# A separate raw-weight buffer shared with the count-lookup scratch, earlier weight loads for both layers, and a split output store

A Trainium2 kernel in raw Bass, reviewed for correctness before it was run.

## The reference

~~~python
import numpy as np
import jax
import jax.numpy as jnp
def _softmax(x, axis=-1):
    return jax.nn.softmax(x, axis=axis)
def _gelu(x):
    return jax.nn.gelu(x, approximate=True)
def _silu(x):
    return jax.nn.silu(x)
def _sigmoid(x):
    return jax.nn.sigmoid(x)
def _layernorm(x, axis=-1, eps=1e-05):
    m = jnp.mean(x, axis=axis, keepdims=True)
    v = jnp.var(x, axis=axis, keepdims=True)
    return (x - m) / jnp.sqrt(v + eps)
def _scatter_add(tgt, idx, src, axis=0):
    return tgt.at[idx].add(src)
def _segment_sum(src, seg, n):
    return jax.ops.segment_sum(src, seg, n)
kernel_name = 'mk_gnn_preln_d2_gnn_r8_53c5c5'
def setup_inputs(seed: int=0):
    np.random.seed(seed)
    _w = jnp.asarray
    def _rec_inputs():
        import jax
        import jax.numpy as jnp
        _gk = jax.random.key(seed)
        x = -0.000202 + 1 * jax.random.normal(jax.random.fold_in(_gk, 1), (12500, 64), jnp.float32)
        _s = jax.random.randint(jax.random.fold_in(_gk, 2), (200000,), 0, 12500, jnp.int32)
        _d = jax.random.randint(jax.random.fold_in(_gk, 3), (200000,), 0, 12500, jnp.int32)
        _loop = jnp.arange(12500, dtype=jnp.int32)
        src = jnp.concatenate([_s, _d, _loop])
        dst = jnp.concatenate([_d, _s, _loop])
        _o = jnp.argsort(dst, stable=True)
        src = src[_o]
        dst = dst[_o]
        edge_type_65 = jax.random.randint(jax.random.fold_in(_gk, 13), (412500,), 0, 65, jnp.int32)
        return (x, src, dst, edge_type_65)
    x, src, dst, edge_type_65 = _rec_inputs()
    def _L0_gnn_setup():
        import jax, jax.numpy as jnp
        import numpy as np
        N_SRC = 12500
        N_DST = 12500
        N_EDGES = 200000
        D = 64
        key = jax.random.key(seed)
        k1, k2, k3 = jax.random.split(key, 3)
        src_emb = jax.random.normal(k1, (N_SRC, D), dtype=jnp.float32)
        edge_src = jax.random.randint(k2, (N_EDGES,), 0, N_SRC, dtype=jnp.int64)
        edge_dst = jax.random.randint(k3, (N_EDGES,), 0, N_DST, dtype=jnp.int64)
        return {'src_emb': src_emb, 'edge_src': edge_src, 'edge_dst': edge_dst, 'n_dst': N_DST}
    _L0_gnn_all = _L0_gnn_setup()
    _L0_gnn_in = {k: v for k, v in _L0_gnn_all.items() if k in ()}
    del _L0_gnn_all
    def _L1_gnn_setup():
        import jax, jax.numpy as jnp
        import numpy as np
        N, E, D, R, L = (6250, 75000, 64, 65, 2)
        def _rgcn_conv(x, src, dst, edge_type, W_r, W_root, b):
            n, d = x.shape
            r = W_r.shape[0]
            seg = dst * r + edge_type
            msg = x[src]
            agg = jax.ops.segment_sum(msg, seg, num_segments=n * r).reshape(n, r, d)
            cnt = jax.ops.segment_sum(jnp.ones((msg.shape[0],), x.dtype), seg, num_segments=n * r).reshape(n, r, 1)
            mean = agg / jnp.maximum(cnt, 1.0)
            out = jnp.einsum('nrd,rdk->nk', mean, W_r)
            return out + x @ W_root + b
        key = jax.random.key(seed)
        ks = jax.random.split(key, 10)
        x = jax.random.normal(ks[0], (N, D), dtype=jnp.float32)
        edge_index = jax.random.randint(ks[1], (2, E), 0, N, dtype=jnp.int64)
        edge_type = jax.random.randint(ks[2], (E,), 0, R, dtype=jnp.int64)
        s = 1.0 / np.sqrt(D)
        W = jax.random.normal(ks[3], (L, R, D, D), dtype=jnp.float32) * s
        root = jax.random.normal(ks[4], (L, D, D), dtype=jnp.float32) * s
        bias = jax.random.normal(ks[5], (L, D), dtype=jnp.float32) * 0.01
        res_W = jax.random.normal(ks[6], (L, D, D), dtype=jnp.float32) * s
        res_b = jax.random.normal(ks[7], (L, D), dtype=jnp.float32) * 0.01
        return {'x': x, 'edge_index': edge_index, 'edge_type': edge_type, 'W': W, 'root': root, 'bias': bias, 'res_W': res_W, 'res_b': res_b}
    _L1_gnn_all = _L1_gnn_setup()
    _L1_gnn_in = {k: v for k, v in _L1_gnn_all.items() if k in ('W', 'root', 'bias', 'res_W', 'res_b')}
    del _L1_gnn_all
    return {'x': x, 'src': src, 'dst': dst, 'edge_type_65': edge_type_65, 'L1_gnn_W': _L1_gnn_in['W'], 'L1_gnn_root': _L1_gnn_in['root'], 'L1_gnn_bias': _L1_gnn_in['bias'], 'L1_gnn_res_W': _L1_gnn_in['res_W'], 'L1_gnn_res_b': _L1_gnn_in['res_b']}
def reference(x, src, dst, edge_type_65, L1_gnn_W, L1_gnn_root, L1_gnn_bias, L1_gnn_res_W, L1_gnn_res_b):
    import jax
    import jax.numpy as jnp
    def _L0_gnn_ref(src_emb, edge_src, edge_dst, n_dst):
        import jax, jax.numpy as jnp
        import numpy as np
        N_SRC = 12500
        N_DST = 12500
        N_EDGES = 200000
        D = 64
        n_src = src_emb.shape[0]
        ones = jnp.ones(edge_src.shape[0], dtype=src_emb.dtype)
        out_deg = jax.ops.segment_sum(ones, edge_src, num_segments=n_src)
        in_deg = jax.ops.segment_sum(ones, edge_dst, num_segments=n_dst)
        src_norm = jnp.clip(out_deg, 1.0) ** (-0.5)
        dst_norm = jnp.clip(in_deg, 1.0) ** (-0.5)
        h_src = src_emb * src_norm[:, None]
        msgs = h_src[edge_src]
        agg = jax.ops.segment_sum(msgs, edge_dst, num_segments=n_dst)
        return agg * dst_norm[:, None]
    def _L1_gnn_ref(x, edge_index, edge_type, W, root, bias, res_W, res_b):
        import jax, jax.numpy as jnp
        import numpy as np
        N, E, D, R, L = (6250, 75000, 64, 65, 2)
        def _rgcn_conv(x, src, dst, edge_type, W_r, W_root, b):
            n, d = x.shape
            r = W_r.shape[0]
            seg = dst * r + edge_type
            msg = x[src]
            agg = jax.ops.segment_sum(msg, seg, num_segments=n * r).reshape(n, r, d)
            cnt = jax.ops.segment_sum(jnp.ones((msg.shape[0],), x.dtype), seg, num_segments=n * r).reshape(n, r, 1)
            mean = agg / jnp.maximum(cnt, 1.0)
            out = jnp.einsum('nrd,rdk->nk', mean, W_r)
            return out + x @ W_root + b
        src, dst = (edge_index[0], edge_index[1])
        h = x
        for l in range(W.shape[0]):
            conv = _rgcn_conv(h, src, dst, edge_type, W[l], root[l], bias[l])
            conv = jax.nn.relu(conv)
            res = jax.nn.relu(h @ res_W[l] + res_b[l])
            h = conv + res
        return h
    edge_index = jnp.stack([src, dst])
    h = jnp.maximum(_layernorm(x, axis=-1), 0.0)
    x = x + _L0_gnn_ref(h, src, dst, 12500)
    h = jnp.maximum(_layernorm(x, axis=-1), 0.0)
    x = x + _L1_gnn_ref(h, edge_index, edge_type_65, L1_gnn_W, L1_gnn_root, L1_gnn_bias, L1_gnn_res_W, L1_gnn_res_b)
    return x
_drawn_inputs = setup_inputs
def setup_inputs(seed=0):
    import zlib
    import numpy as np
    out = dict(_drawn_inputs(seed))
    spreads = {}
    factors = {'L1_gnn_bias': 8.0, 'L1_gnn_res_b': 23.448}
    for name, (base, spread) in spreads.items():
        noise = np.random.default_rng([zlib.crc32(name.encode()), seed]).standard_normal(out[name].shape)
        drawn = base * np.exp(spread * noise) if base else spread * noise
        out[name] = jnp.asarray(drawn.astype(out[name].dtype))
    for name, factor in factors.items():
        out[name] = (out[name] * factor).astype(out[name].dtype)
    return out
~~~

## The kernel before

This version passed the check below.

Parts that the change does not touch are left out, as marked.

~~~python
import concourse.bass as bass
from concourse import mybir
from contextlib import ExitStack
P = 128
class Chain:
    def __init__(self, eng, sem):
        self.eng, self.sem, self.n, self.base = eng, sem, 0, 0
    def __call__(self, ins, wait_alone=None):
        self.n += 1
        ins.then_inc(self.sem, 1)
        if wait_alone:
            wait_alone(self.eng, self.sem, self.base + self.n)
        else:
            self.eng.wait_ge(self.sem, self.base + self.n)
    def enter(self, i, per):
        self.before, self.per = self.n, per
        self.base, self.n = i * per + self.before, 0
    def leave(self, rounds):
        assert self.n == self.per, (self.n, self.per)
        self.base, self.n = 0, self.before + rounds * self.per
def gnn_kernel(nc, N, E, R, D, x, src, dst, etype, W, root, bias, res_W, res_b,
               tile_base, iota_row, part_col, ident_in, step_diff, out):
    f32, bf16, i32 = mybir.dt.float32, mybir.dt.bfloat16, mybir.dt.int32
    ALU, ACT, AX = mybir.AluOpType, mybir.ActivationFunctionType, mybir.AxisListType
    NB = -(-N // P)
    S = NB
    T = -(-E // (P * S))
    J = 3
    K = T // J
    HALF = (T + 1) // 2
    SIGNS = 4
    ET = S * T
    FULL = E // P
    REST = E - FULL * P
    CH = -(-(ET + T) // P)
    ETP = CH * P
    GW = D + R
    RX = R + 2
    YW = RX * D
    BANK = 512
    YC = -(-YW // BANK)
    SG = 3
    YG = -(-YC // SG)
    EPS = 1e-5
    assert T == J * K and S % 2 == 0 and NB * P * RX < 1 << 24
    ctx = ExitStack()
    with ctx:
        def sb(name, shape, dt):
            return ctx.enter_context(nc.sbuf_tensor(name, shape, dt))
        def pb(name):
            return ctx.enter_context(nc.psum_tensor(name, [P, BANK], f32))
        def sem(name):
            return ctx.enter_context(nc.semaphore(name))
        h0_table = nc.dram_tensor("h0_table", [NB * P, D], f32, kind="Internal").ap()
        y_table = [nc.dram_tensor(f"y_table{l}", [(NB + 1) * P * RX, D], f32, kind="Internal").ap()
                   for l in range(2)]
        rel_row = nc.dram_tensor("rel_row", [CH * P, P], bf16, kind="Internal").ap()
        dump = nc.dram_tensor("dump", [P, 2, 16], f32, kind="Internal").ap()
        y_rows = [t.rearrange("(n r) d -> n (r d)", r=RX) for t in y_table]
        x_sb = sb("x_sb", [P, NB + 1, D], f32)
        src_i = sb("src_i", [P, ETP], i32)
        dst_rel = sb("dst_rel", [P, ETP], bf16)
        type_b = sb("type_b", [P, ETP], bf16)
        w_sb = sb("w_sb", [P, ETP], f32)
        counts_row = sb("counts_row", [P, (NB + 3) * 2 * R], bf16)
        counts = counts_row[:, :].rearrange("p (b a r) -> p b a r", a=2, r=R)
        rows = sb("rows", [P, J, K, GW], f32)
        onehot = sb("onehot", [P, 2, K, 2 * P], f32)
        onehot_t = sb("onehot_t", [P, 2, K * P], bf16)
        rel_b = sb("rel_b", [P, 2, K * P], bf16)
        type_oh = sb("type_oh", [P, K, R], f32)
        ystage = sb("ystage", [P, 2, SG * BANK], f32)
        w_parts = sb("w_parts", [P, 3, YW], bf16)
        brow = sb("brow", [1, 3 * D], f32)
        ones = sb("ones", [1, P], f32)
        idx_st = sb("idx_st", [P, J, K], i32)
        iota = sb("iota", [P, 2 * P], bf16)
        iota_f = sb("iota_f", [P, 2 * P], f32)
        pcol = sb("pcol", [P, 2], f32)
        tbase = sb("tbase", [P, CH], f32)
        ident = sb("ident", [P, P], f32)
        zeros = sb("zeros", [P, GW], f32)
        eps = sb("eps", [P, 1], f32)
        rr = sb("rr", [P, 2, 2 * D], f32)
        h = sb("h", [P, D], f32)
        h_rest = sb("h_rest", [P, D], f32)
        h_parts = sb("h_parts", [P, 2, 2, D], bf16)
        hT = sb("hT", [P, 2, P], bf16)
        ident_b = sb("ident_b", [P, P], bf16)
        cnt = sb("cnt", [P, R], f32)
        step_cnt = sb("step_cnt", [P, 2, 3, 2, R], bf16)
        win_cnt = sb("win_cnt", [P, 1], f32)
        ones_col = sb("ones_col", [P, 1], f32)
        flag = sb("flag", [1, 1], i32)
        edge_cnt = sb("edge_cnt", [P, K], f32)
        agg = sb("agg", [P, D], f32)
        stats = sb("stats", [P, 6], f32)
        mv = sb("mv", [P, 2], f32)
        col = sb("col", [P, 4], f32)
        nrm = sb("nrm", [P, 4, NB + 1], f32)
        def flat(t):
            return t[:, :, :].rearrange("p a b -> p (a b)") if len(t.shape) == 3 \
                else t[:, :, :, :].rearrange("p a b c -> p (a b c)")
        raw_src = flat(onehot)[:, 0:ETP].bitcast(i32)
        flat_counts = counts_row[:, :].bitcast(f32)
        raw_dst = flat_counts[:, 0:ETP].bitcast(i32)
        w_raw = flat(onehot)[:, 0:YW]
        raw_type = w_sb[:, :].bitcast(i32)
        f_src, f_dst, f_type = (flat(onehot)[:, 0:ETP], flat_counts[:, 0:ETP], w_sb[:, :])
        rel_raw = flat(rows)[:, 0:ETP // 2].bitcast(bf16)
        in_win = flat(rows)[:, ETP // 2:ETP].bitcast(bf16)
        src_lo = w_sb[:, 0:ET].bitcast(bf16).rearrange("p (t b) -> p t b", b=2)
        src_hi = flat(w_parts).bitcast(f32)[:, 0:ET].bitcast(bf16).rearrange("p (t b) -> p t b", b=2)
        lo_half = flat(w_parts).bitcast(f32)[:, ET:ET + ET // K * SIGNS]
        signs_sb = flat(rows)[:, ETP:ETP + NB]
        diff = flat(rows)[:, ETP + P:ETP + 2 * P]
        hist_oh = flat(ystage).bitcast(bf16)[:, 0:4 * K * P].rearrange("p (a k n) -> p a k n", a=2, k=K)
        xc = flat_counts[:, 0:(NB + 1) * D].rearrange("p (b d) -> p b d", d=D)
        HB = (NB + 2) // 2
        sq = flat(onehot)[:, 0:HB * D].rearrange("p (b d) -> p b d", d=D)
        g_at = [YW]
        def g_buf(n):
            g_at[0] += n
            return flat(onehot)[:, g_at[0] - n:g_at[0]]
        g_eq, g_dup, g_below, g_target_b = (g_buf(P) for _ in range(4))
        g_rows, g_old, g_new, g_block = (g_buf(D + 1) for _ in range(4))
        g_target, g_rank, g_cnt = (g_buf(1) for _ in range(3))
        g_edge, g_idx = g_buf(3).bitcast(i32), g_buf(3).bitcast(i32)
        TILES = FULL + (1 if REST else 0)
        BEYOND = 1 << 23
        FAR = 1 << 22
        sums_table = [None] + [nc.dram_tensor(f"sums_table{l}", [(NB + 1) * P, D + 1], f32, kind="Internal").ap()
                               for l in range(3)]
        pair_table = nc.dram_tensor("pair_table", [(NB + 1) * P * R, 1], f32, kind="Internal").ap()
        block_ps = [pb(f"block_ps{i}") for i in range(2)]
        y_ps = [pb(f"y_ps{i}") for i in range(2)]
        t_ps = ctx.enter_context(nc.psum_tensor("t_ps", [P, 2 * BANK], bf16))
        look_ps = [pb(f"look_ps{i}") for i in range(2)]
# ... lines 139 to 178 left out
        keys_ready = sem("keys_ready")
        w_loaded = [sem(f"w_loaded{l}") for l in range(2)]
        w_ready = [sem(f"w_ready{l}") for l in range(2)]
        passed = sem("passed")
        out_saved = sem("out_saved")
        gathered = [[sem(f"gathered{l}{j}") for j in range(J)] for l in range(3)]
        idx_staged = [sem(f"idx_staged{l}") for l in range(3)]
# ... lines 186 to 189 left out
        block_read = [sem(f"block_read{l}") for l in range(3)]
        h_ready = [sem(f"h_ready{l}") for l in range(3)]
        hT_done = [sem(f"hT_done{l}") for l in range(2)]
        hT_ready = [sem(f"hT_ready{l}") for l in range(2)]
# ... lines 194 to 201 left out
        look_read = sem("look_read")
        block = ctx.enter_context(nc.Block())
        N_CONST = 5
        XF = N // P
        XR = N - XF * P
        EVAC = 4
        TG = -(-CH // EVAC)
        def y_cols(c):
            return min(BANK, YW - c * BANK)
        def group_cols(g):
            return min(SG * BANK, YW - g * SG * BANK)
        Y_AFTER = ((), (0, 1), range(2, YG))
        def wait_alone(eng, sem, value):
            eng.wait_ge(sem, value)
            eng.sem_inc(passed, 1)
        @block.sync
        def _(sp):
            for to, of in ((iota_f, iota_row), (pcol, part_col), (tbase, tile_base), (ident, ident_in),
                           (diff, step_diff)):
                sp.dma_start(to if to is diff else to[:, :], of).then_inc(loaded["consts"], 16)
            sp.wait_ge(fill, 5)
            for name, raw, of in (("type", raw_type, etype), ("dst", raw_dst, dst), ("src", raw_src, src)):
                v = raw.rearrange("p (c e) -> p c e", e=P)
                c0 = FULL // P
                r0 = FULL - c0 * P
                sp.dma_start(v[:, 0:c0, :], of[0:c0 * P * P].rearrange("(c p e) -> p c e", p=P, e=P))\
                  .then_inc(loaded[name], 16)
                sp.dma_start(v[0:r0, c0, :], of[c0 * P * P:FULL * P].rearrange("(p e) -> p e", e=P))\
                  .then_inc(loaded[name], 16)
                sp.dma_start(v[r0:r0 + 1, c0, 0:REST], of[FULL * P:E].rearrange("(p e) -> p e", p=1))\
                  .then_inc(loaded[name], 16)
            sp.dma_start(x_sb[:, 1:XF + 1, :], x[0:XF * P, :].rearrange("(b p) d -> p b d", p=P))\
              .then_inc(loaded["x"], 16)
            sp.dma_start(x_sb[0:XR, XF + 1, :], x[XF * P:N, :]).then_inc(loaded["x"], 16)
            def load_weights(l):
                wv = w_raw.rearrange("d (r k) -> d r k", k=D)
                for half in (0, D):
                    sp.dma_start(wv[half:half + D, 0:R, :], W[l].rearrange("r d k -> d r k"))\
                      .then_inc(w_loaded[l], 16)
                    sp.dma_start(wv[half:half + D, R, :], root[l]).then_inc(w_loaded[l], 16)
                    sp.dma_start(wv[half:half + D, R + 1, :], res_W[l]).then_inc(w_loaded[l], 16)
                sp.dma_start(brow[:, D:2 * D], bias[l:l + 1, :]).then_inc(w_loaded[l], 16)
                sp.dma_start(brow[:, 2 * D:3 * D], res_b[l:l + 1, :]).then_inc(w_loaded[l], 16)
            sp.wait_ge(raw_f, 2)
            sp.dma_start(rel_row.rearrange("(c p) e -> p c e", p=P),
                         rel_raw.rearrange("p (c e) -> p c e", e=P)).then_inc(rel_saved, 16)
            sp.wait_ge(h0_ready, 1)
            sp.dma_start(h0_table.rearrange("(b p) d -> p b d", p=P), xc[:, 1:NB + 1, :])\
              .then_inc(h0_saved, 16)
            load_weights(0)
            def load_rr(l, s, par):
                sp.dma_start(rr[:, par, :], y_rows[l - 1][bass.ds(s * P, P), R * D:YW])\
                  .then_inc(rr_loaded[l][par], 16)
            def load_rel(m, slot):
                if isinstance(m, int):
                    of = rel_row[m * K:(m + 1) * K, :]
                else:
                    of = rel_row[bass.ds(m * K, K), :]
                sp.dma_start(rel_b[:, slot, :],
                             of.rearrange("k e -> (k e)").partition_broadcast(P))\
                  .then_inc(relb_loaded[slot], 16)
            def save_y(l, s, u):
                for g in range(YG):
                    slot = (YG * u + g) % 2
                    wait_alone(sp, y_read[l], s * YC + min(g * SG + SG, YC) + 1)
                    sp.dma_start(y_rows[l][bass.ds(s * P, P), g * SG * BANK:g * SG * BANK + group_cols(g)],
                                 ystage[:, slot, 0:group_cols(g)]).then_inc(y_saved[l][slot], 16)
            def all_y_saved(l):
                n = YG * (S + 1)
                for slot in range(2):
                    sp.wait_ge(y_saved[l][slot], 16 * ((n + 1 - slot) // 2 + 1))
            sp.wait_ge(flag_ready, 1)
            in_windows = sp.value_load(flag[0:1, 0:1], min_val=0, max_val=1)
            with sp.If(in_windows == 1):
                for l in range(3):
                    if l < 2:
                        for slot in range(2):
                            sp.dma_start(dump[:, slot, :], ystage[:, slot, 0:16]).then_inc(y_saved[l][slot], 16)
                    if l >= 1:
                        all_y_saved(l - 1)
                        if l == 1:
                            load_weights(1)
                        sp.dma_start(rr[:, 0, :], y_rows[l - 1][0:P, R * D:YW]).then_inc(rr_loaded[l][0], 16)
                    if l == 1:
                        sp.wait_ge(rel_saved, 16)
                        for m in range(2):
                            load_rel(m, m)
                    with sp.Fori(0, S // 2) as i:
                        for u in range(2):
                            s = i * 2 + u
                            if l == 1:
                                for d in range(2, 2 + J):
                                    sp.wait_ge(oht_ready, s * J + d - 1)
                                    load_rel(s * J + d, (J * u + d) % 2)
                            if l >= 1:
                                sp.wait_ge(h_ready[l], s + 1)
                                load_rr(l, s + 1, 1 - u)
                            if l < 2:
                                save_y(l, s, u)
                    if l < 2:
                        save_y(l, S, S % 2)
            with sp.Else():
                for kind in range(4):
# ... lines 305 to 311 left out
                for kind in range(4):
# ... lines 313 to 331 left out
                    if l >= 1:
                        sp.dma_start(rr[:, 0, :], y_rows[l - 1][0:P, R * D:YW]).then_inc(rr_loaded[l][0], 16)
                    sp.wait_ge(tile_through[kind], TILES + 1)
                    def load_block(s):
                        wait_alone(sp, block_read[l], s + 1)
                        sp.dma_start(g_block, sums_table[kind][bass.ds(s * P, P), :] if not isinstance(s, int)
                                     else sums_table[kind][s * P:s * P + P, :]).then_inc(block_loaded[l], 16)
                    with sp.Fori(0, S // 2) as i:
                        for u in range(2):
                            s = i * 2 + u
                            load_block(s)
                            if l >= 1:
                                sp.wait_ge(h_ready[l], s + 1)
                                load_rr(l, s + 1, 1 - u)
                            if l < 2:
                                save_y(l, s, u)
                    load_block(S)
                    if l < 2:
                        save_y(l, S, S % 2)
                        all_y_saved(l)
                        if l == 0:
                            load_weights(1)
            sp.wait_ge(h_ready[2], S + 2)
            sp.dma_start(out[0:XF * P, :].rearrange("(b p) d -> p b d", p=P), x_sb[:, 1:XF + 1, :])\
              .then_inc(out_saved, 16)
            sp.dma_start(out[XF * P:N, :], x_sb[0:XR, XF + 1, :]).then_inc(out_saved, 16)
            sp.wait_ge(out_saved, 32)
        @block.gpsimd
        def _(pool):
            for raw in (raw_type, raw_dst, raw_src):
                pool.memset(raw[:, FULL // P * P:ETP], -1).then_inc(fill, 1)
            for b0, b1 in ((0, 1), (XF + 1, NB + 1)):
                pool.memset(x_sb[:, b0:b1, :].rearrange("p b d -> p (b d)"), 0.0).then_inc(fill, 1)
            pool.memset(zeros[:, :], 0.0).then_inc(fill, 1)
            pool.memset(eps[:, :], EPS).then_inc(fill, 1)
            pool.memset(ones[:, :], 1.0).then_inc(fill, 1)
            pool.memset(brow[:, 0:D], 0.0).then_inc(fill, 1)
            pool.memset(flat(ystage), 0.0).then_inc(fill, 1)
            pool.memset(ones_col[:, :], 1.0).then_inc(fill, 1)
            G = nc.gpsimd
            p_step = Chain(pool, pool_step)
            def fold(of, to, scratch):
                w = D // 2
                while w:
# ... lines 376 to 380 left out
            pool.wait_ge(keys_ready, 1)
            block_halves = [(b0, min(b0 + HB, NB + 1)) for b0 in range(0, NB + 1, HB)]
            for b0, b1 in block_halves:
                fold(x_sb[:, b0:b1, :], nrm[:, 2, b0:b1], sq[:, 0:b1 - b0, :])
            p_step(G.tensor_scalar(nrm[:, 2, :], nrm[:, 2, :], 1.0 / D, None, ALU.mult))
            p_step(G.tensor_tensor(xc, x_sb[:, :, :], nrm[:, 2, :].unsqueeze(2).to_broadcast([P, NB + 1, D]),
                                   ALU.subtract))
            for b0, b1 in block_halves:
                p_step(G.tensor_tensor(sq[:, 0:b1 - b0, :], xc[:, b0:b1, :], xc[:, b0:b1, :], ALU.mult))
                fold(sq[:, 0:b1 - b0, :], nrm[:, 0, b0:b1], sq[:, 0:b1 - b0, :])
            p_step(G.tensor_scalar(nrm[:, 0, :], nrm[:, 0, :], 1.0 / D, None, ALU.mult))
            pool.sem_inc(sq_in, 1)
# ... lines 393 to 452 left out
        def _(act):
            def root_of(n, dst_ap, src_ap, **more):
                act.wait_ge(sq_in, n)
                nc.scalar.activation(dst_ap, src_ap, ACT.Sqrt, **more).then_inc(sq_out, 1)
            act.wait_ge(fill, 11)
            act.wait_ge(halves_ready, 1)
            nc.scalar.activation(col[:, 3:4], lo_half[:, 0:1], ACT.Sign)
            with act.Fori(0, ET // K // 2) as i:
                for v in range(2):
                    q = i * 2 + v
                    act.wait_ge(hist_done, q + 1)
                    for a in range(SIGNS):
                        ins = nc.scalar.activation(hist_oh[:, v, K - SIGNS + a, 0:P], iota[:, 0:P], ACT.Sign,
                                                   bias=lo_half[:, bass.ds(q * SIGNS + a, 1)], scale=-1.0)
                    ins.then_inc(signs_ready, 1)
            root_of(1, nrm[:, 0, :], nrm[:, 0, :], bias=eps[:, :])
            root_of(2, nrm[:, 1, :], nrm[:, 1, :])
            def stage(l, s, j):
# ... lines 471 to 473 left out
            def stage_counts(s, par):
                of = counts[:, 0:3, :, :] if isinstance(s, int) else counts[:, bass.ds(s, 3), :, :]
                nc.scalar.activation(step_cnt[:, par, :, :, :].rearrange("p b a r -> p (b a r)"),
                                     of.rearrange("p b a r -> p (b a r)"), ACT.Copy).then_inc(step_cnt_ready, 1)
            def emit_y(l, s, u, i, parts=range(YG)):
                for g in parts:
                    if g == 0:
                        act.wait_ge(hT_done[l], s + 1 + 1)
                        nc.scalar.activation(hT[:, :, :].rearrange("p a n -> p (a n)"), t_ps[:, 0:2 * P], ACT.Copy)\
                          .then_inc(hT_ready[l], 1)
                    n = YG * u + g
                    act.wait_ge(y_saved[l][n % 2], (i * YG + n // 2 + 1) * 16)
                    for c in range(g * SG, min(g * SG + SG, YC)):
                        act.wait_ge(y_done[l], s * YC + c + 1)
                        o = (c - g * SG) * BANK
                        nc.scalar.activation(ystage[:, n % 2, o:o + y_cols(c)],
                                             y_ps[c % 2][:, 0:y_cols(c)], ACT.Copy).then_inc(y_read[l], 1)
            act.wait_ge(flag_ready, 1)
            in_windows = act.value_load(flag[0:1, 0:1], min_val=0, max_val=1)
            with act.If(in_windows == 1):
                for l in range(3):
                    act.wait_ge(keys_ready, 1 if l == 0 else 2)
                    act.wait_ge(agg_done[l], J)
                    for j in range(J):
                        stage(l, 0, j)
                    if l < 2:
                        nc.scalar.activation(col[:, 3:4], eps[:, :], ACT.Copy).then_inc(y_read[l], 1)
                    if l == 1:
                        stage_counts(0, 0)
                    with act.Fori(0, S // 2) as i:
                        for u in range(2):
                            s = i * 2 + u
                            act.wait_ge(agg_done[l], s * J + 1 + J)
                            stage(l, s + 1, 0)
                            if l == 1:
                                act.wait_ge(look_done, s * J + 1)
                                stage_counts(s + 1, 1 - u)
                            if l == 0:
                                root_of(s * 2 + 3, col[:, 1:2], col[:, 0:1])
                                root_of(s * 2 + 4, col[:, 2:3], mv[:, 1:2], bias=eps[:, :])
                            for j in range(1, J):
                                act.wait_ge(agg_done[l], s * J + j + 1 + J)
                                stage(l, s + 1, j)
                                if l < 2:
                                    emit_y(l, s, u, i, Y_AFTER[j])
                    if l == 0:
                        root_of(S * 2 + 3, col[:, 1:2], col[:, 0:1])
                        root_of(S * 2 + 4, col[:, 2:3], mv[:, 1:2], bias=eps[:, :])
                    if l < 2:
                        emit_y(l, S, S % 2, S // 2)
            with act.Else():
                for l in range(2):
                    nc.scalar.activation(col[:, 3:4], eps[:, :], ACT.Copy).then_inc(y_read[l], 1)
                    def finish_act(s, u, i):
                        if l == 0:
                            root_of(s * 2 + 3, col[:, 1:2], col[:, 0:1])
                            root_of(s * 2 + 4, col[:, 2:3], mv[:, 1:2], bias=eps[:, :])
                        emit_y(l, s, u, i)
                    with act.Fori(0, S // 2) as i:
                        for u in range(2):
                            finish_act(i * 2 + u, u, i)
                    finish_act(S, S % 2, S // 2)
        @block.tensor
        def _(pe):
# ... lines 538 to 570 left out
            def transform(l, s, parts=range(YG)):
                if 0 in parts:
                    pe.wait_ge(h_ready[l], s + 1 + 1)
                    for a in range(2):
                        ins = nc.tensor.transpose(t_ps[:, a * P:(a + 1) * P],
# ... lines 576 to 578 left out
                for c in [c for g in parts for c in range(g * SG, min(g * SG + SG, YC))]:
# ... lines 580 to 582 left out
                    for a in range(3):
                        ins = nc.tensor.matmul(y_ps[c % 2][:, 0:n], hT[:, a // 2, :],
                                               w_parts[:, a, c * BANK:c * BANK + n],
                                               start=a == 0, stop=a == 2 and not lastc)
                    if lastc:
                        o = R * D - c * BANK
                        ins = nc.tensor.matmul(y_ps[c % 2][:, o:o + 2 * D], ones[:, :], brow[:, D:3 * D],
                                               start=False, stop=True)
                    ins.then_inc(y_done[l], 1)
            def lookup(jn, par):
                for k in range(K):
# ... lines 594 to 596 left out
                    for n in range(4):
                        a, half = n // 2, n % 2
                        c = step_cnt[:, par, at + a, half, :]
                        ins = nc.tensor.matmul(o, onehot_t[:, a, k * P:(k + 1) * P], c,
                                               start=n == 0, stop=n == 3)
                ins.then_inc(look_done, 1)
            pe.wait_ge(flag_ready, 1)
            in_windows = pe.value_load(flag[0:1, 0:1], min_val=0, max_val=1)
            with pe.If(in_windows == 1):
                for l in range(3):
# ... lines 607 to 617 left out
                    if l < 2:
                        pe.wait_ge(w_ready[l], 1)
                    with pe.Fori(0, S // 2) as i:
                        for u in range(2):
                            s = i * 2 + u
                            for j in range(J):
# ... lines 624 to 637 left out
                                for k in range(K):
# ... lines 639 to 642 left out
                                    for a, b in enumerate(banks):
                                        ins = nc.tensor.matmul(
                                            block_ps[b][:, 0:width],
                                            onehot[:, (J * u + j) % 2, k, a * P:(a + 1) * P],
                                            rows[:, j, k, 0:width],
                                            start=(t == HALF and a == 1), stop=(t == HALF - 1 and a == 0))
# ... lines 649 to 660 left out
            with pe.Else():
                for kind in range(4):
# ... lines 663 to 676 left out
                    if l in (0, 1):
                        pe.wait_ge(w_ready[l], 1)
                        nc.tensor.transpose(t_ps[:, 0:P], ident_b[:, :], ident_b[:, :]).then_inc(hT_done[l], 1)
                        with pe.Fori(0, S // 2) as i:
# ... lines 681 to 684 left out
        def _(dve):
            V = nc.vector
# ... lines 687 to 693 left out
            step(V.tensor_tensor(f_dst.rearrange("p (c e) -> p c e", e=P),
                                 raw_dst.rearrange("p (c e) -> p c e", e=P),
                                 tbase[:, :].unsqueeze(2).to_broadcast([P, CH, P]), ALU.subtract))
            V.tensor_copy(rel_raw, f_dst).then_inc(raw_f, 1)
            step(V.tensor_scalar(in_win, f_dst, 0.0, None, ALU.is_ge))
# ... lines 699 to 710 left out
            V.tensor_scalar(flag[:, :], look_ps[0][0:1, 0:1], float(E), None, ALU.is_equal).then_inc(flag_ready, 1)
            tmp = flat(onehot)[:, 0:ETP].bitcast(i32)
            step(V.tensor_single_scalar(tmp, src_i[:, :], P - 1, ALU.bitwise_and))
            step(V.tensor_copy(src_lo, tmp[:, 0:ET].unsqueeze(2).to_broadcast([P, ET, 2])))
# ... lines 715 to 721 left out
            def bcast_iota(n, k):
                return iota[:, 0:n].unsqueeze(1).to_broadcast([P, k, n])
            def part(t, q, n):
                return t[:, bass.ds(q * K, K)].unsqueeze(2).to_broadcast([P, K, n])
            dve.wait_ge(fill, 11)
            with dve.Fori(0, ET // K // 2) as i:
# ... lines 728 to 752 left out
            def make_onehot(l, q, u, j):
                dve.wait_ge(agg_done[l], q + 2)
                ins = V.tensor_tensor(onehot[:, (J * u + j) % 2, :, :], bcast_iota(2 * P, K),
                                      part(dst_rel, q, 2 * P), ALU.is_equal)
                if l == 0:
                    ins = V.tensor_tensor(rows[:, j, :, D:GW], bcast_iota(R, K), part(type_b, q, R),
                                          ALU.is_equal)
                ins.then_inc(onehot_ready[l], 1)
            def split_h(l, s):
                dve.wait_ge(hT_done[l], s + 1)
                step(V.tensor_scalar_max(h_parts[:, :, 0, :],
                                         h[:, :].unsqueeze(1).to_broadcast([P, 2, D]), 0.0))
                step(V.scalar_tensor_tensor(h_rest[:, :], h[:, :], 0.0, h_parts[:, 0, 0, :],
                                            ALU.max, ALU.subtract))
                step(V.tensor_copy(h_parts[:, 0, 1, :], h_rest[:, :]))
                V.tensor_tensor(h_parts[:, 1, 1, :], h_rest[:, :], h_parts[:, 0, 1, :], ALU.subtract)\
                 .then_inc(h_ready[l], 1)
            def split_w(l):
                dve.wait_ge(w_loaded[l], 16 * 8)
                step(V.tensor_copy(w_parts[:, 0, :], w_raw))
                step(V.tensor_tensor(w_raw, w_raw, w_parts[:, 0, :], ALU.subtract))
                step(V.tensor_copy(w_parts[:, 1, :], w_raw))
                step(V.tensor_tensor(w_parts[0:D, 2, :], w_raw[0:D, :], w_parts[0:D, 1, :], ALU.subtract))
                V.tensor_copy(w_parts[D:P, 2, :], w_parts[D:P, 0, :]).then_inc(w_ready[l], 1)
                dve.wait_ge(w_ready[l], 1)
            def finish_block0(s, stored=False):
                at = s if isinstance(s, int) else None
                ps = block_ps[1 - (s % 2 if at is not None else s_par[0])]
                xs = x_sb[:, at, :] if at is not None else x_sb[:, bass.ds(s, 1), :].rearrange("p a d -> p (a d)")
                c_hi, c_lo = (counts[:, at, a, :] if at is not None else
                              counts[:, bass.ds(s, 1), a, :].rearrange("p a d -> p (a d)") for a in range(2))
                if stored:
                    ps = g_block
                    dve.wait_ge(block_loaded[0], (s + 1) * 16)
                    step(V.tensor_copy(col[:, 0:1], ps[:, D:D + 1]))
                else:
                    dve.wait_ge(block_done[0], s + 1)
                    step(V.tensor_reduce(col[:, 0:1], ps[:, D:GW], AX.X, ALU.add))
                V.tensor_scalar_max(col[:, 0:1], col[:, 0:1], 1.0).then_inc(sq_in, 1)
# ... lines 792 to 794 left out
                if not stored:
                    step(V.tensor_copy(c_hi, cnt[:, :]))
                    V.tensor_tensor(c_lo, cnt[:, :], c_hi, ALU.subtract)
                dve.wait_ge(sq_out, s * 2 + 3)
                step(V.reciprocal(col[:, 1:2], col[:, 1:2]))
# ... lines 800 to 803 left out
                step(V.reciprocal(col[:, 2:3], col[:, 2:3]))
                step(V.tensor_scalar(h[:, :], xs, mv[:, 0:1], col[:, 2:3], ALU.subtract, ALU.mult))
                split_h(0, s)
            def finish_block(l, s, stored=False):
# ... lines 808 to 823 left out
                else:
                    xs = x_sb[:, at, :] if at is not None else \
                        x_sb[:, bass.ds(s, 1), :].rearrange("p a d -> p (a d)")
                    V.tensor_tensor(xs, xs, h[:, :], ALU.add).then_inc(h_ready[l], 1)
            def make_onehot_t(m, slot, uses):
                dve.wait_ge(relb_loaded[slot], uses * 16)
                for a in range(2):
                    ins = V.tensor_scalar(onehot_t[:, a, :], rel_b[:, slot, :], pcol[:, a:a + 1], None, ALU.is_equal)
                ins.then_inc(oht_ready, 1)
            def read_lookup(m):
                to = part(type_b, m, R) if not isinstance(m, int) else \
                    type_b[:, m * K:(m + 1) * K].unsqueeze(2).to_broadcast([P, K, R])
                step(V.tensor_tensor(type_oh[:, :, :], bcast_iota(R, K), to, ALU.is_equal))
                dve.wait_ge(look_done, m + 1)
                for b, (k0, k1) in enumerate(((0, min(7, K)), (7, K))):
                    ins = V.tensor_tensor(type_oh[:, k0:k1, :],
                                          look_ps[b][:, 0:(k1 - k0) * R].rearrange("p (k r) -> p k r", r=R),
                                          type_oh[:, k0:k1, :], ALU.mult)
                ins.then_inc(look_read, 1)
                dve.wait_ge(look_read, m + 1)
                wv = w_sb[:, bass.ds(m * K, K)] if not isinstance(m, int) else w_sb[:, m * K:(m + 1) * K]
                step(V.tensor_reduce(edge_cnt[:, :], type_oh[:, :, :], AX.X, ALU.add))
                step(V.tensor_scalar_max(edge_cnt[:, :], edge_cnt[:, :], 1.0))
                step(V.reciprocal(wv, edge_cnt[:, :]))
            s_par, s_half = [0], [None]
            n_before = step.n
            dve.wait_ge(flag_ready, 1)
            in_windows = dve.value_load(flag[0:1, 0:1], min_val=0, max_val=1)
            with dve.If(in_windows == 1):
                for l in range(3):
                    if l == 0:
                        split_w(0)
                    if l == 1:
                        dve.wait_ge(idx_staged[0], J * (S + 1))
                        step(V.tensor_scalar(src_i[:, :], src_i[:, :], float(P), float(RX), ALU.add, ALU.mult))
                        V.tensor_tensor(src_i[:, :], src_i[:, :], type_b[:, :], ALU.add).then_inc(keys_ready, 1)
                    V.tensor_copy(col[:, 0:1], eps[:, :]).then_inc(h_ready[l], 1)
                    if l == 1:
                        split_w(1)
# ... lines 863 to 889 left out
            with dve.Else():
# ... lines 891 to 896 left out
                for kind in range(4):
# ... lines 898 to 939 left out
                    if kind == 0:
                        continue
                    dve.sem_inc(h_ready[l], 1)
                    dve.sem_inc(block_read[l], 1)
                    def finish_dve(s):
# ... lines 945 to 953 left out
_NAMES = ["x", "src", "dst", "edge_type_65", "L1_gnn_W", "L1_gnn_root", "L1_gnn_bias", "L1_gnn_res_W",
          "L1_gnn_res_b"]
def layout(N, E):
# ... lines 957 to 962 left out
    return {
        "tile_base": np.ascontiguousarray(base.reshape(ch, P).T.astype(np.float32)),
        "iota_row": np.tile(np.arange(2 * P, dtype=np.float32), (P, 1)),
# ... lines 966 to 969 left out
def kernel(**inputs):
# ... lines 971 to 976 left out
    N, D = inputs["x"].shape
    E = inputs["src"].shape[0]
    for name, a in [(n, inputs[n]) for n in _NAMES] + list(layout(N, E).items()):
        a = _np.ascontiguousarray(a)
        arrays[f"in_{name}"] = a
        args.append(nc.dram_tensor(f"in_{name}", a.shape, _mybir.dt.from_np(a.dtype), kind="ExternalInput").ap())
    args.append(nc.dram_tensor("out_0", (N, D), _mybir.dt.float32, kind="ExternalOutput").ap())
    gnn_kernel(nc, N, E, inputs["L1_gnn_W"].shape[1], D, *args)
    r = _run(nc, [arrays], core_ids=[0])
    return r.results[0]["out_0"]
~~~

## The change

The raw relation weights move out of the `onehot` buffer into their own `w_raw` tensor. Layer 0's weights can then load during preprocessing, and layer 1's weights during the first aggregation layer. To pay for the space, the buffers that only the layer-1 count lookup needs (`onehot_t`, `rel_b`, `type_oh`, `step_cnt`) become views inside `w_raw`, used once the last weights have been split. Biases are loaded separately, and the output is stored in two steps so that most of it leaves before the last blocks finish.

~~~diff
--- before.py
+++ after.py
@@ -65,11 +65,18 @@
         counts_row = sb("counts_row", [P, (NB + 3) * 2 * R], bf16)
         counts = counts_row[:, :].rearrange("p (b a r) -> p b a r", a=2, r=R)
         rows = sb("rows", [P, J, K, GW], f32)
         onehot = sb("onehot", [P, 2, K, 2 * P], f32)
-        onehot_t = sb("onehot_t", [P, 2, K * P], bf16)
-        rel_b = sb("rel_b", [P, 2, K * P], bf16)
-        type_oh = sb("type_oh", [P, K, R], f32)
+        w_raw = sb("w_raw", [P, YW], f32)
+        room = [0]
+        def lookup_buf(n, dt):
+            room[0] += n
+            assert room[0] <= YW
+            return w_raw[:, room[0] - n:room[0]].bitcast(dt) if dt != f32 else w_raw[:, room[0] - n:room[0]]
+        onehot_t = lookup_buf(K * P, bf16).rearrange("p (a n) -> p a n", a=2)
+        rel_b = lookup_buf(K * P, bf16).rearrange("p (a n) -> p a n", a=2)
+        type_oh = lookup_buf(K * R, f32).rearrange("p (k r) -> p k r", r=R)
+        step_cnt = lookup_buf(6 * R, bf16).rearrange("p (s b a r) -> p s b a r", s=2, b=3, a=2)
         ystage = sb("ystage", [P, 2, SG * BANK], f32)
         w_parts = sb("w_parts", [P, 3, YW], bf16)
         brow = sb("brow", [1, 3 * D], f32)
         ones = sb("ones", [1, P], f32)
@@ -87,9 +94,8 @@
         h_parts = sb("h_parts", [P, 2, 2, D], bf16)
         hT = sb("hT", [P, 2, P], bf16)
         ident_b = sb("ident_b", [P, P], bf16)
         cnt = sb("cnt", [P, R], f32)
-        step_cnt = sb("step_cnt", [P, 2, 3, 2, R], bf16)
         win_cnt = sb("win_cnt", [P, 1], f32)
         ones_col = sb("ones_col", [P, 1], f32)
         flag = sb("flag", [1, 1], i32)
         edge_cnt = sb("edge_cnt", [P, K], f32)
@@ -103,9 +109,8 @@
                 else t[:, :, :, :].rearrange("p a b c -> p (a b c)")
         raw_src = flat(onehot)[:, 0:ETP].bitcast(i32)
         flat_counts = counts_row[:, :].bitcast(f32)
         raw_dst = flat_counts[:, 0:ETP].bitcast(i32)
-        w_raw = flat(onehot)[:, 0:YW]
         raw_type = w_sb[:, :].bitcast(i32)
         f_src, f_dst, f_type = (flat(onehot)[:, 0:ETP], flat_counts[:, 0:ETP], w_sb[:, :])
         rel_raw = flat(rows)[:, 0:ETP // 2].bitcast(bf16)
         in_win = flat(rows)[:, ETP // 2:ETP].bitcast(bf16)
@@ -117,9 +122,9 @@
         hist_oh = flat(ystage).bitcast(bf16)[:, 0:4 * K * P].rearrange("p (a k n) -> p a k n", a=2, k=K)
         xc = flat_counts[:, 0:(NB + 1) * D].rearrange("p (b d) -> p b d", d=D)
         HB = (NB + 2) // 2
         sq = flat(onehot)[:, 0:HB * D].rearrange("p (b d) -> p b d", d=D)
-        g_at = [YW]
+        g_at = [0]
         def g_buf(n):
             g_at[0] += n
             return flat(onehot)[:, g_at[0] - n:g_at[0]]
         g_eq, g_dup, g_below, g_target_b = (g_buf(P) for _ in range(4))
@@ -215,8 +220,18 @@
             eng.wait_ge(sem, value)
             eng.sem_inc(passed, 1)
         @block.sync
         def _(sp):
+            def load_weights(l):
+                wv = w_raw[:, :].rearrange("d (r k) -> d r k", k=D)
+                for half in (0, D):
+                    sp.dma_start(wv[half:half + D, 0:R, :], W[l].rearrange("r d k -> d r k"))\
+                      .then_inc(w_loaded[l], 16)
+                    sp.dma_start(wv[half:half + D, R, :], root[l]).then_inc(w_loaded[l], 16)
+                    sp.dma_start(wv[half:half + D, R + 1, :], res_W[l]).then_inc(w_loaded[l], 16)
+            def load_biases(l):
+                sp.dma_start(brow[:, D:2 * D], bias[l:l + 1, :]).then_inc(w_loaded[l], 16)
+                sp.dma_start(brow[:, 2 * D:3 * D], res_b[l:l + 1, :]).then_inc(w_loaded[l], 16)
             for to, of in ((iota_f, iota_row), (pcol, part_col), (tbase, tile_base), (ident, ident_in),
                            (diff, step_diff)):
                 sp.dma_start(to if to is diff else to[:, :], of).then_inc(loaded["consts"], 16)
             sp.wait_ge(fill, 5)
@@ -232,24 +247,16 @@
                   .then_inc(loaded[name], 16)
             sp.dma_start(x_sb[:, 1:XF + 1, :], x[0:XF * P, :].rearrange("(b p) d -> p b d", p=P))\
               .then_inc(loaded["x"], 16)
             sp.dma_start(x_sb[0:XR, XF + 1, :], x[XF * P:N, :]).then_inc(loaded["x"], 16)
-            def load_weights(l):
-                wv = w_raw.rearrange("d (r k) -> d r k", k=D)
-                for half in (0, D):
-                    sp.dma_start(wv[half:half + D, 0:R, :], W[l].rearrange("r d k -> d r k"))\
-                      .then_inc(w_loaded[l], 16)
-                    sp.dma_start(wv[half:half + D, R, :], root[l]).then_inc(w_loaded[l], 16)
-                    sp.dma_start(wv[half:half + D, R + 1, :], res_W[l]).then_inc(w_loaded[l], 16)
-                sp.dma_start(brow[:, D:2 * D], bias[l:l + 1, :]).then_inc(w_loaded[l], 16)
-                sp.dma_start(brow[:, 2 * D:3 * D], res_b[l:l + 1, :]).then_inc(w_loaded[l], 16)
+            load_weights(0)
+            load_biases(0)
             sp.wait_ge(raw_f, 2)
             sp.dma_start(rel_row.rearrange("(c p) e -> p c e", p=P),
                          rel_raw.rearrange("p (c e) -> p c e", e=P)).then_inc(rel_saved, 16)
             sp.wait_ge(h0_ready, 1)
             sp.dma_start(h0_table.rearrange("(b p) d -> p b d", p=P), xc[:, 1:NB + 1, :])\
               .then_inc(h0_saved, 16)
-            load_weights(0)
             def load_rr(l, s, par):
                 sp.dma_start(rr[:, par, :], y_rows[l - 1][bass.ds(s * P, P), R * D:YW])\
                   .then_inc(rr_loaded[l][par], 16)
             def load_rel(m, slot):
@@ -279,12 +286,16 @@
                             sp.dma_start(dump[:, slot, :], ystage[:, slot, 0:16]).then_inc(y_saved[l][slot], 16)
                     if l >= 1:
                         all_y_saved(l - 1)
                         if l == 1:
-                            load_weights(1)
+                            load_biases(1)
                         sp.dma_start(rr[:, 0, :], y_rows[l - 1][0:P, R * D:YW]).then_inc(rr_loaded[l][0], 16)
+                    if l == 0:
+                        sp.wait_ge(w_ready[0], 1)
+                        load_weights(1)
                     if l == 1:
                         sp.wait_ge(rel_saved, 16)
+                        sp.wait_ge(w_ready[1], 1)
                         for m in range(2):
                             load_rel(m, m)
                     with sp.Fori(0, S // 2) as i:
                         for u in range(2):
@@ -350,13 +361,15 @@
                         save_y(l, S, S % 2)
                         all_y_saved(l)
                         if l == 0:
                             load_weights(1)
-            sp.wait_ge(h_ready[2], S + 2)
-            sp.dma_start(out[0:XF * P, :].rearrange("(b p) d -> p b d", p=P), x_sb[:, 1:XF + 1, :])\
-              .then_inc(out_saved, 16)
+                            load_biases(1)
+            for b0, b1, finished in ((0, S - 2, S), (S - 2, XF, S + 2)):
+                sp.wait_ge(h_ready[2], finished)
+                sp.dma_start(out[b0 * P:b1 * P, :].rearrange("(b p) d -> p b d", p=P), x_sb[:, b0 + 1:b1 + 1, :])\
+                  .then_inc(out_saved, 16)
             sp.dma_start(out[XF * P:N, :], x_sb[0:XR, XF + 1, :]).then_inc(out_saved, 16)
-            sp.wait_ge(out_saved, 32)
+            sp.wait_ge(out_saved, 48)
         @block.gpsimd
         def _(pool):
             for raw in (raw_type, raw_dst, raw_src):
                 pool.memset(raw[:, FULL // P * P:ETP], -1).then_inc(fill, 1)
@@ -498,8 +511,9 @@
                         stage(l, 0, j)
                     if l < 2:
                         nc.scalar.activation(col[:, 3:4], eps[:, :], ACT.Copy).then_inc(y_read[l], 1)
                     if l == 1:
+                        act.wait_ge(w_ready[1], 1)
                         stage_counts(0, 0)
                     with act.Fori(0, S // 2) as i:
                         for u in range(2):
                             s = i * 2 + u
@@ -768,11 +782,11 @@
                 V.tensor_tensor(h_parts[:, 1, 1, :], h_rest[:, :], h_parts[:, 0, 1, :], ALU.subtract)\
                  .then_inc(h_ready[l], 1)
             def split_w(l):
                 dve.wait_ge(w_loaded[l], 16 * 8)
-                step(V.tensor_copy(w_parts[:, 0, :], w_raw))
-                step(V.tensor_tensor(w_raw, w_raw, w_parts[:, 0, :], ALU.subtract))
-                step(V.tensor_copy(w_parts[:, 1, :], w_raw))
+                step(V.tensor_copy(w_parts[:, 0, :], w_raw[:, :]))
+                step(V.tensor_tensor(w_raw[:, :], w_raw[:, :], w_parts[:, 0, :], ALU.subtract))
+                step(V.tensor_copy(w_parts[:, 1, :], w_raw[:, :]))
                 step(V.tensor_tensor(w_parts[0:D, 2, :], w_raw[0:D, :], w_parts[0:D, 1, :], ALU.subtract))
                 V.tensor_copy(w_parts[D:P, 2, :], w_parts[D:P, 0, :]).then_inc(w_ready[l], 1)
                 dve.wait_ge(w_ready[l], 1)
             def finish_block0(s, stored=False):
~~~

## The check

The check is the build for the chip, then a run in the instruction-level simulator with its race detector on. The run must end, and the outputs must be finite and agree with the reference within bounds. The ways it can end:

A. it passes
B. a data race: two accesses to the same memory (SBUF, PSUM or DRAM) that nothing orders, a PSUM bank conflict among them
C. a semaphore race: a wait that different increments can meet, or an increment or clear that is not ordered with a wait and can change what the wait sees
D. deadlock or hang: instructions wait on each other for ever, whether the build finds the cycle, the simulator stops, or the run times out
E. NaN or inf turns up in an output or on the way
F. wrong values: finite, but they differ from the reference by more than the check allows
G. a read of memory that was never written or still holds another tile's data, or an access out of bounds
H. the build refuses the kernel: no space, an operand or instruction that the hardware rules do not allow, or a check of the builder such as low-precision accumulation
I. the chip stops the program with an error

## The review, before the run

Sizes: NB = S = 98, T = 33, K = 11, J = 3, ETP = 3328, YW = 4288, XF = 97, XR = 84.

**SBUF space.** `w_raw` adds 17152 B per partition. The four removed tensors free 5632 + 5632 + 2860 + 1560 = 15684 B. The visible tensors total about 195.4 KB (decimal), under the roughly 208 KiB usable and even under 192 KiB (196608 B). The views use 1408 + 1408 + 715 + 390 = 3921 words, within 4288. A narrowing bitcast of a slice at a nonzero offset already exists in `in_win`. Shapes and indexing match the old tensors.

**`w_raw`, layer 0.** Nothing else visible writes it early, so the early `load_weights(0)` needs no wait. The count is six weight DMAs plus two bias DMAs, 8 × 16 = 128, which matches `dve.wait_ge(w_loaded[l], 16 * 8)`.

**`w_raw`, layer 1 load during layer 0.** `sp.wait_ge(w_ready[0], 1)` precedes it. `w_ready[0]` comes from the last instruction of `split_w(0)`, and every earlier access to `w_raw` there is a waited `step`. Safe.

**`w_parts` reuse.** `split_w(1)` must not overwrite `w_parts` while layer-0 transforms read it. The early weights bring `w_loaded[1]` only to 96. The last 32 come from `load_biases(1)`, which still follows `all_y_saved(l - 1)`. So 128 still implies that layer-0 transforms are finished, and the same wait protects `brow`.

**Lookup views over `w_raw`.**
- `rel_b` is written by SP only after `sp.wait_ge(w_ready[1], 1)`.
- `step_cnt` is written by ACT only after `act.wait_ge(w_ready[1], 1)`.
- `onehot_t` and `type_oh` are written by DVE after `split_w(1)`, which ends by waiting on `w_ready`.
- PE reads `onehot_t` and `step_cnt` after the existing ready semaphores. No weights are loaded afterwards.

**Deadlock.** SP's wait on `w_ready[0]` needs only DMAs already issued. At layer 1, `split_w(1)` needs the biases, which SP issues before its own `w_ready[1]` wait. DVE reaches `split_w(1)` before any visible `relb_loaded` wait, and ACT has staged block 0 before it blocks. No cycle.

**Output.** `h_ready[2]` counts 1 + 99 = 100 = S + 2. A value of S = 98 means blocks 0..96 are finished, and the first store reads `x_sb[:, 1:97]`. DVE may then still write blocks 97 and 98, which are disjoint. The second store (block 97) and the 84-row tail wait for 100. The row ranges 0–12288, 12288–12416 and 12416–12500 cover `out`. Three DMAs give 48.

**Least trusted place: the ordering that `w_loaded[0]` used to carry.** Before, those DMAs followed `sp.wait_ge(h0_ready, 1)`, so DVE left `split_w(0)` ordered after GpSimd's layernorm. Now those DMAs do not follow it. Three aliases that might depend on this:
- `sq` in `onehot` (GpSimd) against `make_onehot` (DVE). ACT waits for `sq_in` values 1 and 2. GpSimd gives the first after its `sq` work. The second needs the degree histogram in PSUM, which GpSimd cannot read, as the Trainium skill's PSUM page says, and ACT's visible code does not evacuate it. DVE therefore has to produce `nrm[:, 1, :]`. If DVE also raises `sq_in`, it must come after GpSimd's increment, or the old version would already have had a semaphore race. That orders `sq` before `make_onehot`, though the lines are not shown.
- `lo_half` in `w_parts`, read by ACT, against `split_w(0)`. ACT feeds `signs_ready`, PE consumes the signs, and DVE needs the finished histogram. Ordered.
- `rel_raw` in `rows`, read by the store to `rel_row`, against `make_onehot` writing `rows[:, j, :, D:GW]`. This needs a wait on DVE's side, such as one on `rel_saved`. DMAs on one queue need not complete in order. An explicit wait probably exists in the omitted lines.

**`g_at` from 0.** These buffers now overlap the old weight and `sq` area. In the visible code they are used only in the `Else` path. Edges sorted by destination, with cumulative drift of a few hundred, stay inside the 256-wide windows, so that path should not run.

**Numerics.** The arithmetic is unchanged.

A 80%, B 11%, C 2%, D 2%, E 1%, F 1%, G 1%, H 2%, I 0%.

Forecast: A

## The result

The version passed the check.

## Which parts matter

Each of these was run through the same check:

- the change without its part at lines 236 to 251 (from `def load_weights(l):`) of the kernel before: failed with a data race ("RaceCondition: Single-core race (core 0) / WRITE(w_parts) without proper synchronization with prior op READ(w_parts) which is PE instruction #12733, but this WRITE is only synchronized with PE instructions through #12730. / Prior Instruction I-2883 :  PE Matmult wait:S[y_read0]>=883 out=[dt.float32@y_ps0_set:[[512, 128], [1, 512]]] in=[dt.bfloat16@w_parts_set:[[12864, 128], [1, 512]], dt.bfloat16@hT_set:[[256, 128], [1, 128]]] start_tensor_calc=True stop_tensor_calc=False tile_size=(128, 128) tile_position=(0, 0) ")
- the change without its part at lines 283 to 358 (from `load_weights(1)`) of the kernel before: failed with a data race ("RaceCondition: Single-core race (core 0) / WRITE(w_raw) without proper synchronization with prior op WRITE(w_raw) that updates w_loaded1 to 16, but this WRITE only waited on w_loaded1 >= 0. Both are SDMA packets (numbered per (queue, engine) ring, over the whole run, in the order their producers registered them): prior is packets on HWDGE queue of SP (qSPDynamicHW) engines 0,1,2,3,4,5,6,7,8,9,10,11,12,13,14,15 (#326 on engine 0); current is packets on HWDGE queue of SP (qSPDynamicHW) engines 0,1,2,3,4,5,6,7,8,9,10,11,12,13,14,15 (#333 on engine 0): the t")

## Why

The version holds because, in the printed `If` branch, `w_parts` and `w_raw`, whose uses moved, have semaphores between those uses. The runs with parts left out bear on both.

**`w_parts`: when layer 1 may overwrite layer 0's split weights.** Layer 1's raw weights now arrive during layer 0. `split_w(1)` writes `w_parts`, which PE still reads for layer 0's transforms. The gate is a count. The new `load_weights(l)` issues six DMAs, so the early load brings `w_loaded[1]` to 96, while `dve.wait_ge(w_loaded[l], 16 * 8)` asks for 128. The last 32 come from `load_biases(1)`, which SP issues after `all_y_saved` for layer 0. A saved block has been copied out by ACT, and ACT waited on `y_done` for the matmuls. The same order protects `brow`.

The run without lines 236 to 251 shows the slip. It keeps the old `load_weights`, defined later in the same function and including the biases, so the early call alone reaches 128. The tool reported `WRITE(w_parts) without proper synchronization with prior op READ(w_parts)`, against a matmul waiting on `S[y_read0]>=883`. `y_read[0]` starts with one increment and gets nine per block, and 883 = 1 + 98·9. That matmul therefore belongs to block 98, the last one of layer 0.

**`w_raw`: when the lookup views may be written.** `rel_b` and `step_cnt` now lie inside `w_raw`. SP waits `sp.wait_ge(w_ready[1], 1)` before `load_rel`, and ACT waits `act.wait_ge(w_ready[1], 1)` before `stage_counts(0, 0)`. DVE writes `onehot_t` and `type_oh` after its own `split_w(1)`, which ends by waiting on `w_ready[l]`.

The run without lines 283 to 358 has no such wait on SP and loads layer 1's weights just before the lookup rows. It failed with `WRITE(w_raw) without proper synchronization with prior op WRITE(w_raw) that updates w_loaded1 to 16`. Both DMAs sit on SP's queue, and queue order did not count as ordering. The spacing from #326 to #333 fits six weight DMAs, the `rr` load and then the first `load_rel`, if each takes one number. That run also lacks `load_biases(1)`, so `w_loaded[1]` would stop at 96 and `split_w(1)` would wait for ever. The race was reported first.

**`w_raw`: layer 1's load over layer 0's.** `sp.wait_ge(w_ready[0], 1)` comes before the early `load_weights(1)`. Every access to `w_raw` in `split_w(0)` is a waited `step` before that increment. A run with only this wait removed: not run.

**Output.** `h_ready[2]` gets one increment at the start and one per block. The value S = 98 means blocks 0 to 96 are finished, and the first store reads `x_sb[:, 1:97]`. A wait of 97 would not by itself cover block 96 (not run). Three stores make the final wait 48.

**Not settled.** The second run removes several lines together, so it does not isolate SP's `w_ready[1]` wait from the early load. ACT's wait alone was not left out in any run. The early load of layer 0 removes an indirect order between DVE's `split_w(0)` and GpSimd's layer-norm work. The pass shows that no race was found there, but the lines that order it are among those left out.

## On a chip

The pass does not show that the earlier weight loads save any time, and no run on a chip is shown. The DMA page of the Trainium skill says that intermediate values of a semaphore shared by several DMAs do not tell which bytes have landed; by the code, the wait for 128 equals the whole total of the eight loads, so it does not depend on such a value.

## The review in hindsight

The forecast of A was right, and two steps decided it. The first was the count for `w_parts`: "The early weights bring `w_loaded[1]` only to 96. The last 32 come from `load_biases(1)`, which still follows `all_y_saved(l - 1)`." The run that let the early load reach 128 failed on exactly that buffer, with DVE's write against PE's read.

The second was the line that `rel_b` "is written by SP only after `sp.wait_ge(w_ready[1], 1)`". The run lacking that wait failed on `w_raw`.

The place it trusted least, the order formerly carried by `w_loaded[0]`, did no harm. The review closed it by inference from `sq_in`, `signs_ready` and an expected `rel_saved` wait, and it said that the lines were not shown. Neither run with a part left out tests that inference. The 11% left for a data race named the way in which both runs with parts left out failed; the version itself did not.

## What to carry to other kernels

When a load is moved earlier, check what else its old position ordered. Here the count on `w_loaded[1]` also kept layer 0's `w_parts` alive, and letting the early load supply the full count gave a race. When scratch views are placed inside a staging buffer, check for each engine or queue that writes them what orders its first write after the buffer's last load and last consumer. Issuing two DMAs in order on one queue does not order their writes, as the DMA page of the Trainium skill states, and the race detector in the second run did not accept it as an order.
